# Start-up of the attention pipeline: Q/K/V products of the first two images issued together, with own PSUM banks for the Q/K products and a split shared between GpSimd and VectorE

A Trainium2 kernel in raw Bass, reviewed for correctness before it was run.

## The reference

~~~python
import numpy as np
import jax
import jax.numpy as jnp
def _softmax(x, axis=-1):
    return jax.nn.softmax(x, axis=axis)
def _gelu(x):
    return jax.nn.gelu(x, approximate=True)
def _silu(x):
    return jax.nn.silu(x)
def _sigmoid(x):
    return jax.nn.sigmoid(x)
def _layernorm(x, axis=-1, eps=1e-05):
    m = jnp.mean(x, axis=axis, keepdims=True)
    v = jnp.var(x, axis=axis, keepdims=True)
    return (x - m) / jnp.sqrt(v + eps)
def _scatter_add(tgt, idx, src, axis=0):
    return tgt.at[idx].add(src)
def _segment_sum(src, seg, n):
    return jax.ops.segment_sum(src, seg, n)
kernel_name = 'mk_conv_seq_d2_conv_nchw512_r4_beae93'
def setup_inputs(seed: int=0):
    np.random.seed(seed)
    _w = jnp.asarray
    def _rec_inputs():
        import jax
        import jax.numpy as jnp
        _gk = jax.random.key(seed)
        x = 7.22e-05 + 1 * jax.random.normal(jax.random.fold_in(_gk, 1), (16, 128, 32, 32), jnp.float32)
        return x
    x = _rec_inputs()
    def _L0_conv_setup():
        import jax, jax.numpy as jnp
        import numpy as np
        NUM_HEADS = 8
        NUM_GROUPS = 32
        EPS = 1e-05
        RESCALE = 1.0
        def _group_norm(x, w, b):
            B, C, L = x.shape
            g = x.reshape(B, NUM_GROUPS, C // NUM_GROUPS * L)
            mu = jnp.mean(g, axis=-1, keepdims=True)
            var = jnp.var(g, axis=-1, keepdims=True)
            g = (g - mu) * jax.lax.rsqrt(var + EPS)
            return g.reshape(B, C, L) * w[None, :, None] + b[None, :, None]
        key = jax.random.key(seed)
        ks = jax.random.split(key, 7)
        b, c, h, w = (16, 128, 32, 32)
        return {'x': jax.random.normal(ks[0], (b, c, h, w), jnp.float32), 'norm_w': jax.random.normal(ks[1], (c,), jnp.float32), 'norm_b': jax.random.normal(ks[2], (c,), jnp.float32), 'qkv_w': jax.random.normal(ks[3], (3 * c, c), jnp.float32) * c ** (-0.5), 'qkv_b': jax.random.normal(ks[4], (3 * c,), jnp.float32) * 0.02, 'proj_w': jax.random.normal(ks[5], (c, c), jnp.float32) * c ** (-0.5), 'proj_b': jax.random.normal(ks[6], (c,), jnp.float32) * 0.02}
    _L0_conv_all = _L0_conv_setup()
    _L0_conv_in = {k: v for k, v in _L0_conv_all.items() if k in ('norm_w', 'norm_b', 'qkv_w', 'qkv_b', 'proj_w', 'proj_b')}
    del _L0_conv_all
    def _L1_conv_setup():
        import jax, jax.numpy as jnp
        import numpy as np
        EPS = 1e-08
        def rmsnorm2d(x, weight):
            rms = jnp.mean(jnp.square(x), axis=1, keepdims=True)
            return x * jax.lax.rsqrt(rms + EPS) * weight
        def conv1x1(x, w, b):
            y = jnp.einsum('bchw,oc->bohw', x, w)
            return y + b[None, :, None, None]
        dim, exp = (128, 4)
        hidden = dim * exp
        key = jax.random.key(seed)
        ks = jax.random.split(key, 8)
        s = 1.0 / np.sqrt(dim)
        sh = 1.0 / np.sqrt(hidden)
        return {'x': jax.random.normal(ks[0], (16, dim, 16, 16), dtype=jnp.float32), 'norm1_w': jnp.ones((1, dim, 1, 1), dtype=jnp.float32), 'conv_w': jax.random.uniform(ks[1], (dim, dim), jnp.float32, -s, s), 'conv_b': jax.random.uniform(ks[2], (dim,), jnp.float32, -s, s), 'norm2_w': jnp.ones((1, dim, 1, 1), dtype=jnp.float32), 'ffn_w1': jax.random.uniform(ks[3], (hidden, dim), jnp.float32, -s, s), 'ffn_b1': jax.random.uniform(ks[4], (hidden,), jnp.float32, -s, s), 'ffn_w2': jax.random.uniform(ks[5], (dim, hidden), jnp.float32, -sh, sh), 'ffn_b2': jax.random.uniform(ks[6], (dim,), jnp.float32, -sh, sh)}
    _L1_conv_all = _L1_conv_setup()
    _L1_conv_in = {k: v for k, v in _L1_conv_all.items() if k in ('norm1_w', 'conv_w', 'conv_b', 'norm2_w', 'ffn_w1', 'ffn_b1', 'ffn_w2', 'ffn_b2')}
    del _L1_conv_all
    return {'x': x, 'L0_conv_norm_w': _L0_conv_in['norm_w'], 'L0_conv_norm_b': _L0_conv_in['norm_b'], 'L0_conv_qkv_w': _L0_conv_in['qkv_w'], 'L0_conv_qkv_b': _L0_conv_in['qkv_b'], 'L0_conv_proj_w': _L0_conv_in['proj_w'], 'L0_conv_proj_b': _L0_conv_in['proj_b'], 'L1_conv_norm1_w': _L1_conv_in['norm1_w'], 'L1_conv_conv_w': _L1_conv_in['conv_w'], 'L1_conv_conv_b': _L1_conv_in['conv_b'], 'L1_conv_norm2_w': _L1_conv_in['norm2_w'], 'L1_conv_ffn_w1': _L1_conv_in['ffn_w1'], 'L1_conv_ffn_b1': _L1_conv_in['ffn_b1'], 'L1_conv_ffn_w2': _L1_conv_in['ffn_w2'], 'L1_conv_ffn_b2': _L1_conv_in['ffn_b2']}
def reference(x, L0_conv_norm_w, L0_conv_norm_b, L0_conv_qkv_w, L0_conv_qkv_b, L0_conv_proj_w, L0_conv_proj_b, L1_conv_norm1_w, L1_conv_conv_w, L1_conv_conv_b, L1_conv_norm2_w, L1_conv_ffn_w1, L1_conv_ffn_b1, L1_conv_ffn_w2, L1_conv_ffn_b2):
    import jax
    import jax.numpy as jnp
    def _L0_conv_ref(x, norm_w, norm_b, qkv_w, qkv_b, proj_w, proj_b):
        import jax, jax.numpy as jnp
        import numpy as np
        NUM_HEADS = 8
        NUM_GROUPS = 32
        EPS = 1e-05
        RESCALE = 1.0
        def _group_norm(x, w, b):
            B, C, L = x.shape
            g = x.reshape(B, NUM_GROUPS, C // NUM_GROUPS * L)
            mu = jnp.mean(g, axis=-1, keepdims=True)
            var = jnp.var(g, axis=-1, keepdims=True)
            g = (g - mu) * jax.lax.rsqrt(var + EPS)
            return g.reshape(B, C, L) * w[None, :, None] + b[None, :, None]
        b, c, hh, ww = x.shape
        L = hh * ww
        H = NUM_HEADS
        ch = c // H
        xr = x.reshape(b, c, L)
        hid = _group_norm(xr, norm_w, norm_b)
        qkv = jnp.einsum('oc,bcl->bol', qkv_w, hid) + qkv_b[None, :, None]
        qkv = qkv.reshape(b, H, 3, ch, L)
        q, k, v = (qkv[:, :, 0], qkv[:, :, 1], qkv[:, :, 2])
        scale = 1.0 / ch ** 0.25
        weight = jnp.einsum('bhct,bhcs->bhts', q * scale, k * scale)
        weight = jax.nn.softmax(weight.astype(jnp.float32), axis=-1).astype(weight.dtype)
        a = jnp.einsum('bhts,bhcs->bhct', weight, v)
        h = a.reshape(b, c, L)
        h = jnp.einsum('oc,bcl->bol', proj_w, h) + proj_b[None, :, None]
        h = h.reshape(b, c, hh, ww)
        return (x + h) / RESCALE
    def _L1_conv_ref(x, norm1_w, conv_w, conv_b, norm2_w, ffn_w1, ffn_b1, ffn_w2, ffn_b2):
        import jax, jax.numpy as jnp
        import numpy as np
        EPS = 1e-08
        def rmsnorm2d(x, weight):
            rms = jnp.mean(jnp.square(x), axis=1, keepdims=True)
            return x * jax.lax.rsqrt(rms + EPS) * weight
        def conv1x1(x, w, b):
            y = jnp.einsum('bchw,oc->bohw', x, w)
            return y + b[None, :, None, None]
        gelu = lambda t: jax.nn.gelu(t, approximate=False)
        h = gelu(rmsnorm2d(x, norm1_w))
        x = x + conv1x1(h, conv_w, conv_b)
        h = rmsnorm2d(x, norm2_w)
        h = gelu(conv1x1(h, ffn_w1, ffn_b1))
        x = x + conv1x1(h, ffn_w2, ffn_b2)
        return x
    def _gn(v, G=32, eps=1e-05):
        B_, C_, H_, W_ = v.shape
        g = v.reshape(B_, G, C_ // G, H_, W_)
        m = jnp.mean(g, axis=(2, 3, 4), keepdims=True)
        s = jnp.var(g, axis=(2, 3, 4), keepdims=True)
        return ((g - m) / jnp.sqrt(s + eps)).reshape(v.shape)
    def _ln_c(v, eps=1e-06):
        m = jnp.mean(v, axis=1, keepdims=True)
        s = jnp.var(v, axis=1, keepdims=True)
        return (v - m) / jnp.sqrt(s + eps)
    def _ln_t(v, eps=1e-05):
        m = jnp.mean(v, axis=-1, keepdims=True)
        s = jnp.var(v, axis=-1, keepdims=True)
        return (v - m) / jnp.sqrt(s + eps)
    def _to_tokens(v):
        B_, C_, H_, W_ = v.shape
        return v.reshape(B_, C_, H_ * W_).transpose(0, 2, 1)
    def _from_tokens(t, like):
        B_, C_, H_, W_ = like.shape
        return t.transpose(0, 2, 1).reshape(B_, C_, H_, W_)
    x = _L0_conv_ref(x, L0_conv_norm_w, L0_conv_norm_b, L0_conv_qkv_w, L0_conv_qkv_b, L0_conv_proj_w, L0_conv_proj_b)
    x = _L1_conv_ref(x, L1_conv_norm1_w, L1_conv_conv_w, L1_conv_conv_b, L1_conv_norm2_w, L1_conv_ffn_w1, L1_conv_ffn_b1, L1_conv_ffn_w2, L1_conv_ffn_b2)
    return x
_drawn_inputs = setup_inputs
def setup_inputs(seed=0):
    import zlib
    import numpy as np
    out = dict(_drawn_inputs(seed))
    spreads = {'L1_conv_norm1_w': (1.0, 0.2), 'L1_conv_norm2_w': (1.0, 0.553)}
    factors = {'L0_conv_qkv_b': 4.004,
     'L0_conv_proj_b': 3.537,
     'L1_conv_ffn_b1': 4.39,
     'L1_conv_ffn_b2': 3.014}
    for name, (base, spread) in spreads.items():
        noise = np.random.default_rng([zlib.crc32(name.encode()), seed]).standard_normal(out[name].shape)
        drawn = base * np.exp(spread * noise) if base else spread * noise
        out[name] = jnp.asarray(drawn.astype(out[name].dtype))
    for name, factor in factors.items():
        out[name] = (out[name] * factor).astype(out[name].dtype)
    return out
~~~

## The kernel before

This version passed the check below.

Parts that the change does not touch are left out, as marked.

~~~python
import concourse.bass as bass
from concourse import mybir
from contextlib import ExitStack
IMAGES, C, PIXELS = 16, 128, 1024
HEADS, GROUPS, HIDDEN = 8, 32, 512
CH = C // HEADS
HALF = 512
NT = PIXELS // HALF
NK = PIXELS // 128
UNIT_HEADS = 4
UNITS = IMAGES * HEADS // UNIT_HEADS
STEPS = NT * NK
RING = 4
ROWS = 64
MAX_ROW = ROWS - 2
LEAD = 13
BANKS = 3
TILES = 4 * STEPS
GN_EPS, RMS_EPS = 1e-5, 1e-8
STACK_DMAS, ROW_DMAS, HEAD_DMAS, WEIGHT_DMAS = 12, 8, 8, 6
SCALE = 1.0 / CH ** 0.5
HB = HIDDEN // 128
CONV, FIRST = 2, 4
EARLY_X = 3
QUARTER = 256
LAST_K, GROUP_MEAN, VALUES, GROUP_VAR, PROJ = (0, 1), (0, 3), ((0, 5), (0, 9)), (0, 7), ((0, 13), (1, 1))
QK_STEPS = (5, 9, 13)
SIDE_STEPS = ((1, 3, 5, 7, 9, 13), (1, 5, 9, 13))
LAST_PROJ = (0, 15)
(NORM_W, NORM_B, Q_B, K_B, PROJ_B, RMS1_W, CONV_B, RMS2_W, FFN_B2, V_B, FFN_B1) = range(11)
PARAMS = FFN_B1 + HB
def at_least(eng, sem, value):
    if isinstance(value, int) and value <= 0:
        return
    eng.wait_ge(sem, value)
def settled(eng, sem, value):
    eng.wait_ge(sem, value)
def held(eng, value):
    if not is_number(value):
        eng.compute_val(value)
    return value
def is_number(v):
    return isinstance(v, int)
def score_head(k):
    return 2 * (k // 2) + 1 - k % 2
def proj_step(b, t):
    return LAST_PROJ if t == 1 and b == IMAGES else PROJ[t]
def images_until(b):
    return min(b + 1, IMAGES) if is_number(b) else b + 1
def is_first(b):
    return is_number(b) and b == 0
def has_image(b):
    return not is_number(b) or 0 <= b < IMAGES
def has_unit(u):
    return not is_number(u) or 0 <= u < UNITS
def one(b):
    return slice(b, b + 1) if is_number(b) else bass.ds(b, 1)
def early(c):
    return is_number(c) and c < 2 - FIRST
def norms(c):
    return has_image(c + CONV) or has_image(c + FIRST)
def build(nc, d):
    fp32, fp32r = mybir.dt.float32, mybir.dt.float32r
    ALU, ACT, AX = mybir.AluOpType, mybir.ActivationFunctionType, mybir.AxisListType
    with ExitStack() as ctx:
        def sb(name, shape, dt=fp32):
            return ctx.enter_context(nc.sbuf_tensor(name, shape, dt))
        def sem(name):
            return ctx.enter_context(nc.semaphore(name))
# ... lines 70 to 97 left out
        wconv_high, wconv_low = sb("wconv_high", [128, C], fp32r), sb("wconv_low", [128, C], fp32r)
        w1_high, w1_low = q_high[:, 0:HIDDEN], q_low[:, 0:HIDDEN]
        square1, square2, normed2 = k_full[:, :], hid[:, :], q_full[:, :]
        normed1, act1 = k_high[:, :].bitcast(fp32), k_low[:, :].bitcast(fp32)
        act1_high, act1_low, normed2_high, normed2_low = (
            q_stack[:, place, i, :, :, :].rearrange("p a b f -> p (a b f)") for place in range(2) for i in range(2))
        old_values = values[:, 0, :, :, :].rearrange("p k h i -> p (k h i)")
        inv_rms1, sums = old_values[:, 0:PIXELS], old_values[:, PIXELS:PIXELS + HALF]
        inv_rms2, w12, result = raw[:, :], inv_den[:, :], attn[:, :]
        def act2(t, m):
            return probs[:, HB * t + m, :]
        averager = sb("averager", [128, 32])
        rms_in, rms_out, mean_eps, eps, neg_halves = (sb(name, [128, 16]) for name in (
            "rms_in", "rms_out", "mean_eps", "eps", "neg_halves"))
        psum = ctx.enter_context(nc.psum_tensor("psum", [128, 8, HALF], fp32))
        acc, misc = psum[:, 6, :], psum[:, 7, :]
        HIDDEN_BANKS, CONV_BANKS, SUMS_BANK, OUT_BANK = (0, 1, 2, 7), (3, 4), 5, 6
        def steps_of(part):
            return {None: range(STEPS), 0: range(2), 1: range(2, 7), 2: range(7, 13), 3: range(13, STEPS)}[part]
        def fills(b):
            return is_number(b) and b == -2
        def qk_bank(c, n):
            return psum[:, n, :] if c == 0 else misc
        weights_in, x_in = sem("weights_in"), [sem(f"x_in{n}") for n in range(EARLY_X)]
        x_rest_in = sem("x_rest_in")
        setup_done, stacks_set = sem("setup_done"), sem("stacks_set")
        stack_in, rows_in = sem("stack_in"), sem("rows_in")
        heads_in, inv_out, inv_in = sem("heads_in"), sem("inv_out"), sem("inv_in")
        stats_ready, gn_stats, gn_mean, gn_mix, gn_group, gn_var = (
            sem("stats_ready"), sem("gn_stats"), sem("gn_mean"), sem("gn_mix"), sem("gn_group"), sem("gn_var"))
        gn_scaled = sem("gn_scaled")
        hid_ready, qk_ready, qk_full, qk_high, split_done = (
            sem("hid_ready"), sem("qk_ready"), sem("qk_full"), sem("qk_high"), sem("split_done"))
        v_ready, v_full = sem("v_ready"), sem("v_full")
        max_ready, max_taken, neg_max_ready, high_ready, parts_ready, rows_ready = (
            sem("max_ready"), sem("max_taken"), sem("neg_max_ready"), sem("high_ready"), sem("parts_ready"),
            sem("rows_ready"))
        scores_ready, probs_ready, pv_done, acc_taken = (
# ... lines 136 to 150 left out
        conv_ready, conv_taken, hidden_ready, act2_ready, ffn_ready, result_ready, result_out = (
            sem("conv_ready"), sem("conv_taken"), sem("hidden_ready"), sem("act2_ready"), sem("ffn_ready"),
            sem("result_ready"), sem("result_out"))
        def run(eng, slot, refine, activate=lambda c: None):
            def image(b, parity):
                for half in range(2):
                    slot(b, parity, half)
# ... lines 158 to 190 left out
        def _(sp):
            def load_x(b, signal):
                sp.dma_start(x[:, b, :], d["x"][b]).then_inc(signal, 16)
            def stack(c, half):
                at_least(sp, stack_in, (2 * c + half) * (16 * STACK_DMAS))
                for ready, count, pieces in (
# ... lines 197 to 200 left out
                    for dst, n, part in pieces:
                        for j in range(2):
# ... lines 203 to 206 left out
                            else:
                                to = q_stack[at:at + CH, place, :, :, :, :].rearrange("r p c t i -> r p (c t i)")
                            sp.dma_start(to.bitcast(fp32), part[lines, :].bitcast(fp32)).then_inc(stack_in, 16)
            def maximum_rows(v, t):
                sp.wait_ge(rows_ready, NT * v + t + 1)
# ... lines 212 to 219 left out
            def heads(half):
                for g in range(UNIT_HEADS):
                    h = UNIT_HEADS * half + g
                    rows = slice(CH * h, CH * h + CH)
                    sp.dma_start(attn[rows, :], raw[32 * g:32 * g + CH, :]).then_inc(heads_in, 16)
                    sp.dma_start(den[rows, :], raw[32 * g + CH:32 * g + CH + 1, :].rearrange(
                        "o (k f) -> o k f", k=CH)).then_inc(heads_in, 16)
            def slot(b, parity, half, part=None):
                u = b * 2 + half
                if has_unit(u - 1) and part in (None, 0):
# ... lines 230 to 237 left out
                if half == 0 and has_image(b - 1) and part in (None, 1):
                    sp.wait_ge(inv_ready, b)
                    at_least(sp, proj_ready, (b - 1) * NT)
                    sp.dma_start(d["inv"].rearrange("h (k f) -> (h k) f", k=CH), inv[:, :]).then_inc(inv_out, 16)
                    sp.wait_ge(inv_out, b * 16)
                    for h in range(HEADS):
                        sp.dma_start(inv_den[CH * h:CH * h + CH, :],
                                     d["inv"][h:h + 1, :].broadcast_to([CH, PIXELS])).then_inc(inv_in, 16)
                if has_image(b + 1):
                    at_least(sp, scores_ready, u * TILES)
# ... lines 248 to 253 left out
            def load_ffn_weights(c):
                if c == -FIRST:
                    sp.dma_start(wconv[:, :], d["wconv"]).then_inc(ffn_weights_in, 16)
                else:
                    sp.wait_ge(attn_ready, IMAGES)
                    sp.dma_start(w12, d["w12"]).then_inc(ffn_weights_in, 16)
            def refine(c):
# ... lines 261 to 287 left out
        def _(pool):
            def maximum_parts(v, t):
# ... lines 290 to 294 left out
                nc.gpsimd.tensor_tensor(out=parts[:, :, 1, :], in0=neg_max[:, :, :], in1=parts[:, :, 0, :].bitcast(fp32),
                                        op=ALU.subtract).then_inc(parts_ready, 1)
            def group_statistics(b):
                step = (b + 2) * 5
                pool.wait_ge(mean_taken, b + 3)
                nc.gpsimd.tensor_tensor(out=g_dev, in0=mean_var[:, 0:1], in1=g_mean,
                                        op=ALU.subtract).then_inc(gn_step, 1)
                pool.wait_ge(gn_step, step + 1)
                nc.gpsimd.tensor_tensor(out=g_square, in0=g_dev, in1=g_dev, op=ALU.mult).then_inc(gn_step, 1)
                pool.wait_ge(gn_step, step + 2)
                nc.gpsimd.tensor_tensor(out=g_mix, in0=g_square, in1=mean_var[:, 1:2], op=ALU.add).then_inc(gn_mix, 1)
            def scale_and_shift(b):
                step = (b + 2) * 5
                pool.wait_ge(gn_var, b + 3)
                nc.gpsimd.tensor_tensor(out=g_rstd, in0=g_var, in1=neg_half, op=ALU.pow).then_inc(gn_step, 1)
                pool.wait_ge(gn_step, step + 3)
                at_least(pool, hid_ready, b + 2)
                nc.gpsimd.tensor_tensor(out=g_scale, in0=g_rstd, in1=params[:, NORM_W:NORM_W + 1],
                                        op=ALU.mult).then_inc(gn_step, 1)
                pool.wait_ge(gn_step, step + 4)
                nc.gpsimd.tensor_tensor(out=g_tmp, in0=g_mean, in1=g_scale, op=ALU.mult).then_inc(gn_step, 1)
                pool.wait_ge(gn_step, step + 5)
                nc.gpsimd.tensor_tensor(out=g_shift, in0=params[:, NORM_B:NORM_B + 1], in1=g_tmp,
                                        op=ALU.subtract).then_inc(gn_scaled, 1)
                pool.wait_ge(gn_scaled, b + 3)
                at_least(pool, v_ready, (b + 2) * 2)
                nc.gpsimd.tensor_scalar(hid[:, :], image_of_x(b + 2), g_scale, g_shift,
                                        op0=ALU.mult, op1=ALU.add).then_inc(hid_ready, 1)
            def split(full, high, low, c, n):
                pool.wait_ge(qk_full, 4 * c + 2 * n + 2)
                at_least(pool, stack_in, c * (2 * 16 * STACK_DMAS))
                nc.gpsimd.tensor_copy(high[:, :], full[:, :]).then_inc(qk_high, 1)
                pool.wait_ge(qk_high, 2 * c + n + 1)
                nc.gpsimd.tensor_tensor(out=low[:, :], in0=full[:, :], in1=high[:, :].bitcast(fp32),
                                        op=ALU.subtract).then_inc(split_done, 1)
            def add_projection(b, t):
                pool.wait_ge(proj_taken, b * NT + (t + 1))
                half_image = image_of_x(b, HALF * t, HALF)
                nc.gpsimd.tensor_tensor(out=half_image, in0=attn[:, HALF * t:HALF * t + HALF],
                                        in1=half_image, op=ALU.add).then_inc(added, 1)
            def slot(b, parity, half, part=None):
                u = b * 2 + half
                if half == 0 and has_image(b + 1):
                    split(k_full, k_high, k_low, b + 1, 1)
                if half == 1 and has_image(b - 1) and part in (None, 0):
                    add_projection(b - 1, 1)
                if has_unit(u) and part in (None, 1):
                    maximum_parts(u, 1)
                if half == 0 and has_image(b + 2):
# ... lines 344 to 347 left out
                if half == 1 and has_image(b + 2):
                    split(q_full, q_high, q_low, b + 2, 0)
                if half == 0 and has_image(b - 1) and part in (None, 2):
                    pool.wait_ge(inv_in, b * (16 * HEADS))
                    pool.wait_ge(heads_in, b * (2 * 16 * HEAD_DMAS))
                    nc.gpsimd.tensor_tensor(out=attn[:, :], in0=attn[:, :], in1=inv_den[:, :],
                                            op=ALU.mult).then_inc(attn_ready, 1)
                if half == 0 and has_image(b - 1) and part in (None, 3):
                    add_projection(b - 1, 0)
                    if b == IMAGES:
                        add_projection(b - 1, 1)
            def refine(c):
# ... lines 360 to 370 left out
            nc.gpsimd.memset(neg_halves[:, :], -0.5).then_inc(ffn_setup, 1)
            nc.gpsimd.memset(eps[:, :], RMS_EPS).then_inc(ffn_setup, 1)
            run(pool, slot, refine)
        @block.tensor
        def _(pe):
            def values_of(c, part):
                if part == 0:
                    pe.wait_ge(hid_ready, c + 1)
                for k in range(4):
                    chunk = 4 * part + k
                    last = nc.tensor.matmul(misc[:, 128 * k:128 * k + 128], hid[:, 128 * chunk:128 * chunk + 128],
                                            wv[:, :], start=True, stop=True)
                last.then_inc(v_ready, 1)
            def qk_product(c, n):
                weight, t = ((wq, 0), (wq, 1), (wk, 0), (wk, 1))[n]
                if n > 0 and c > 0:
                    pe.wait_ge(qk_full, c * 4 + n)
                nc.tensor.matmul(qk_bank(c, n), weight[:, :], hid[:, HALF * t:HALF * t + HALF],
                                 start=True, stop=True).then_inc(qk_ready, 1)
            def side_jobs(b, parity, half, s):
                c = b + 2
                if (half, s) == LAST_K and has_image(b + 1):
                    qk_product(b + 1, 3)
                if (half, s) == GROUP_MEAN and (has_image(c) or has_image(b + 1)):
                    at_least(pe, qk_full, images_until(b + 1) * 4)
                if (half, s) == GROUP_MEAN and has_image(c):
                    pe.wait_ge(gn_stats, b + 3)
                    nc.tensor.matmul(misc[:, 0:1], group_mean[:, :], mean_var[:, 0:1],
                                     start=True, stop=True).then_inc(gn_mean, 1)
                if (half, s) == VALUES[0] and has_image(b + 1):
                    if has_image(c):
                        pe.wait_ge(mean_taken, b + 3)
                    values_of(b + 1, 0)
                if (half, s) == GROUP_VAR and has_image(c):
                    at_least(pe, mean_taken, b + 3)
                    at_least(pe, v_full, b * 2 + 3)
                    pe.wait_ge(gn_mix, b + 3)
                    nc.tensor.matmul(misc[:, 0:1], group_mean[:, :], g_mix, start=True, stop=True).then_inc(gn_group, 1)
                if (half, s) == VALUES[1] and has_image(b + 1):
                    if has_image(c):
                        pe.wait_ge(gn_var, b + 3)
                    pe.wait_ge(v_full, b * 2 + 3)
                    values_of(b + 1, 1)
                for t in range(NT):
                    if (half, s) == proj_step(b, t) and has_image(b - 1):
                        if t == 0:
                            at_least(pe, gn_var, images_until(b + 2))
                            at_least(pe, v_full, images_until(b + 1) * 2)
                            at_least(pe, proj_taken, (b - 1) * 2)
                            pe.wait_ge(attn_ready, b)
                        else:
                            pe.wait_ge(proj_taken, b * 2 - 1)
                        nc.tensor.matmul(misc, wp[:, :], attn[:, HALF * t:HALF * t + HALF],
                                         start=True, stop=True).then_inc(proj_ready, 1)
                if half == 1 and s in QK_STEPS and has_image(c):
                    n = QK_STEPS.index(s)
                    if n == 0:
                        pe.wait_ge(hid_ready, b + 3)
                        at_least(pe, gn_var, b + 3)
                        at_least(pe, v_full, images_until(b + 1) * 2)
                        at_least(pe, proj_taken, images_until(b - 1) * NT)
                    qk_product(c, n)
            def wait_for_bank(tile, freed):
                at_least(pe, freed, tile - BANKS + 1)
            def maximum_scores(u, s, k):
                unit, step = max_item(u, s)
                place = unit % RING
                if not has_unit(unit):
                    return
                j, key_half, p, chunk, tile = k % 2, k // 2, step % 2, step // 2, max_tile(u, s, k)
                used = slice(ROWS * j, ROWS * j + MAX_ROW)
                if step == 0 and k == 0:
                    pe.wait_ge(stack_in, unit * (16 * STACK_DMAS) + 16 * STACK_DMAS)
                wait_for_bank(tile, max_taken)
                nc.tensor.matmul(psum[:, BANKS + tile % BANKS, :],
                                 q_stack[used, place, p, chunk % 4, chunk // 4, :],
                                 k_stack[used, place, p, HALF * key_half:HALF * key_half + HALF],
                                 start=True, stop=True).then_inc(max_ready, 1)
            def scores(u, place, s, k):
# ... lines 450 to 454 left out
                wait_for_bank(tile, probs_ready)
                nc.tensor.matmul(psum[:, tile % BANKS, :], k_stack[used, place, p, 128 * chunk:128 * chunk + 128],
                                 q_stack[used, place, p, :, t, :],
                                 start=True, stop=True).then_inc(scores_ready, 1)
            def weigh_values(u, parity, half, s, lo, hi):
                chunk = s % NK
                if lo == 0:
# ... lines 462 to 464 left out
                    if s == 0 and half == 0:
                        pe.wait_ge(v_full, u + 2)
                for k in range(UNIT_HEADS):
                    g = score_head(k)
                    last = nc.tensor.matmul(acc[32 * g:32 * g + 32, lo:hi],
                                            values[:, parity, chunk, UNIT_HEADS * half + g, :],
                                            probs[:, (4 * s + k) % 8, lo:hi],
                                            start=(chunk == 0 and lo == 0), stop=(chunk == NK - 1),
                                            skip_group_check=True)
                if hi == HALF:
                    last.then_inc(pv_done, 1)
            def weigh_before(u, parity, half, s, lo, hi):
                if s == 0:
                    if has_unit(u - 1):
                        if half == 0:
                            weigh_values(u - 1, 1 - parity, 1, STEPS - 1, lo, hi)
                        else:
                            weigh_values(u - 1, parity, 0, STEPS - 1, lo, hi)
                elif has_unit(u):
                    weigh_values(u, parity, half, s - 1, lo, hi)
            def slot(b, parity, half, part=None):
                u = b * 2 + half
                for s in steps_of(part):
                    broken = s in SIDE_STEPS[half] or b == IMAGES and (half, s) == LAST_PROJ
                    middle = 2 if s % NK == 1 and not broken else 1
                    for k in range(4):
                        maximum_scores(u, s, k)
                        if has_unit(u):
                            scores(u, 2 * parity + half, s, k)
                        if k == 1 and broken:
                            side_jobs(b, parity, half, s)
                        if k == middle and not broken:
                            weigh_before(u, parity, half, s, 0, QUARTER)
                    weigh_before(u, parity, half, s, 0 if broken else QUARTER, HALF)
            def product(out, weights, high, low):
                w_high, w_low = weights
                nc.tensor.matmul(out, w_high, high, start=True, stop=False)
                nc.tensor.matmul(out, w_high, low, start=False, stop=False)
                return nc.tensor.matmul(out, w_low, high, start=False, stop=True)
            def convolve(c, t):
                if t == 0:
                    pe.wait_ge(act1_split, c + 1)
                at_least(pe, conv_taken, c * NT + (t - 1))
                half = slice(HALF * t, HALF * t + HALF)
                product(psum[:, CONV_BANKS[t], :], (wconv_high[:, :], wconv_low[:, :]),
                        act1_high[:, half], act1_low[:, half]).then_inc(conv_ready, 1)
            def hidden(c, t):
                half = slice(HALF * t, HALF * t + HALF)
                for m in range(HB):
# ... lines 514 to 516 left out
                    features = slice(128 * m, 128 * m + 128)
                    product(psum[:, HIDDEN_BANKS[m], :], (w1_high[:, features], w1_low[:, features]),
                            normed2_high[:, half], normed2_low[:, half]).then_inc(hidden_ready, 1)
            def down(c, t):
                at_least(pe, result_ready, c * NT + t)
                for m in range(HB):
                    pe.wait_ge(act2_ready, c * (NT * HB) + (t * HB + m + 1))
                    at = HIDDEN + 128 * m
                    mm = nc.tensor.matmul(psum[:, OUT_BANK, :], w12[:, at:at + 128], act2(t, m),
                                          start=(m == 0), stop=(m == HB - 1))
                mm.then_inc(ffn_ready, 1)
# ... lines 528 to 542 left out
            def refine(c):
# ... lines 544 to 548 left out
                if is_number(c) and c == 0:
                    pe.wait_ge(weights_split, 2)
                    pe.wait_ge(probs_ready, UNITS * TILES)
                    pe.wait_ge(acc_taken, UNITS * NT)
                    pe.wait_ge(proj_taken, IMAGES * NT)
                if has_image(c + CONV):
                    convolve(c + CONV, 0)
# ... lines 556 to 565 left out
            pe.wait_ge(setup_done, 3)
            nc.tensor.matmul(misc[:, 0:1], wp[:, :], params[:, V_B:V_B + 1], start=True, stop=True).then_inc(bias_ready, 1)
            pe.wait_ge(bias_taken, 1)
            run(pe, slot, refine)
        @block.scalar
        def _(act):
            def clear_acc(u, s):
                if s % NK == 1 and has_unit(u if s > 1 else u - 1):
                    t = 0 if s > 1 else 1
                    v = u if s > 1 else u - 1
                    act.wait_ge(pv_done, v * STEPS + NK * (t + 1))
                    at_least(act, heads_in, v * (16 * HEAD_DMAS))
                    nc.scalar.copy(raw[:, :].rearrange("p (c t i) -> p c t i", t=NT, i=128)[:, :, t, :],
                                   acc.rearrange("p (c i) -> p c i", i=128)).then_inc(acc_taken, 1)
            def take_qk(c, n):
                act.wait_ge(qk_ready, c * 4 + (n + 1))
                if n == 0:
                    at_least(act, split_done, c * 2)
                full, bias = ((q_full, Q_B), (k_full, K_B))[n // 2]
                nc.scalar.activation(full[:, HALF * (n % 2):HALF * (n % 2) + HALF], qk_bank(c, n), ACT.Identity,
                                     bias=params[:, bias:bias + 1]).then_inc(qk_full, 1)
            def side_jobs(b, parity, half, s):
                u = b * 2 + half
                if (half, s) == LAST_K and has_image(b + 1):
                    take_qk(b + 1, 3)
                if (half, s) == GROUP_MEAN and has_image(b + 2):
                    act.wait_ge(gn_mean, b + 3)
                    at_least(act, gn_scaled, b + 2)
                    nc.scalar.copy(g_mean, misc[:, 0:1]).then_inc(mean_taken, 1)
                if (half, s) == GROUP_VAR and has_image(b + 2):
                    act.wait_ge(gn_group, b + 3)
                    nc.scalar.activation(g_var, misc[:, 0:1], ACT.Identity, bias=gn_eps).then_inc(gn_var, 1)
                if (half, s) in VALUES and has_image(b + 1):
                    part = VALUES.index((half, s))
                    act.wait_ge(v_ready, b * 2 + 3 + part)
                    at_least(act, pv_done, u * STEPS)
                    nc.scalar.copy(values[:, 1 - parity, 4 * part:4 * part + 4, :, 0:CH],
                                   misc.rearrange("p (k h i) -> p k h i", k=4, i=CH)).then_inc(v_full, 1)
                for t in range(NT):
                    if (half, s) == proj_step(b, t) and has_image(b - 1):
                        act.wait_ge(proj_ready, (b - 1) * NT + (t + 1))
                        nc.scalar.activation(attn[:, HALF * t:HALF * t + HALF], misc, ACT.Identity,
                                             bias=out_bias[:, :]).then_inc(proj_taken, 1)
                if half == 1 and s in QK_STEPS and has_image(b + 2):
                    take_qk(b + 2, QK_STEPS.index(s))
            def slot(b, parity, half, part=None):
                u = b * 2 + half
                for s in steps_of(part):
                    clear_acc(u, s)
                    for k in range(UNIT_HEADS):
                        if has_unit(u):
                            tile = u * TILES + 4 * s + k
                            act.wait_ge(scores_ready, tile + 1)
                            if k == 0:
                                at_least(act, pv_done, u * STEPS + (s - 1))
                            nc.scalar.activation(probs[:, tile % 8, :], psum[:, tile % BANKS, :],
                                                 ACT.Exp, scale=SCALE).then_inc(probs_ready, 1)
                    side_jobs(b, parity, half, s)
            def gelu_hidden(c, t):
                for m in range(HB):
                    act.wait_ge(hidden_ready, c * (NT * HB) + (t * HB + m + 1))
                    if m == 0:
                        at_least(act, ffn_ready, c * NT + (t - 1))
                    nc.scalar.activation(act2(t, m), psum[:, HIDDEN_BANKS[m], :], ACT.Gelu,
                                         bias=params[:, FFN_B1 + m:FFN_B1 + m + 1]).then_inc(act2_ready, 1)
            def store(c):
# ... lines 632 to 640 left out
            def refine(c):
                if is_number(c) and -FIRST + 1 < c <= 0:
                    act.wait_ge(added, (c + FIRST + 1 if c < 0 else IMAGES) * NT)
                if has_image(c + FIRST) and not early(c):
                    at_least(act, sums_ready, c + FIRST)
# ... lines 646 to 658 left out
                if has_image(c + CONV - 1):
                    act.wait_ge(normed2_ready, c + CONV)
                    at_least(act, hidden_ready, (c + CONV - 1) * (NT * HB))
                    nc.scalar.copy(normed2_high, normed2).then_inc(normed2_rounded, 1)
            act.wait_ge(weights_in, 16 * WEIGHT_DMAS)
            act.wait_ge(setup_done, 3)
            run(act, slot, refine, activate)
            store(IMAGES - 1)
            act.wait_ge(result_out, 16 * IMAGES)
        @block.vector
        def _(dve):
# ... lines 670 to 679 left out
            def take_maxima(u, s):
# ... lines 681 to 683 left out
                if has_unit(unit):
                    for k in range(4):
                        j, key_half, p, chunk = k % 2, k // 2, step % 2, step // 2
                        dve.wait_ge(max_ready, max_tile(u, s, k) + 1)
                        if step % NK == 0 and k == 0:
                            at_least(dve, neg_max_ready, half_unit - 1)
                        nc.vector.tensor_reduce(maxes[:, chunk // 4, j, 4 * p + chunk % 4, key_half:key_half + 1],
                                                psum[:, BANKS + max_tile(u, s, k) % BANKS, :],
                                                axis=AX.X, op=ALU.max).then_inc(max_taken, 1)
                        if closes and k == 1:
                            close_half(half_unit - 1)
                elif closes:
                    close_half(half_unit - 1)
                if step % NK == 1 and has_unit((half_unit - 1) // NT):
                    turn_half(half_unit - 1)
            def statistics(c, t):
                if c < EARLY_X:
                    dve.wait_ge(x_in[c], 16)
                else:
                    dve.wait_ge(x_rest_in, 16 * (c - EARLY_X + 1))
                at_least(dve, gn_stats, c)
                nc.vector.bn_stats(stats[:, t, :], image_of_x(c, HALF * t, HALF)).then_inc(stats_ready, 1)
            def statistics_of_both(c):
                dve.wait_ge(stats_ready, 2 * c + 2)
                at_least(dve, gn_mix, c)
                nc.vector.memset(settle, 0.0)
                nc.vector.bn_aggr(mean_var[:, :], stats[:, :, :].rearrange("p a b -> p (a b)")).then_inc(gn_stats, 1)
            def side_jobs(b, parity, half, s):
                if half == 1 and has_image(b + 3):
                    if s in (1, 9):
                        statistics(b + 3, s // 9)
                    if s == 9:
                        statistics_of_both(b + 3)
                if half == 0 and fills(b) and s == 0:
                    statistics(0, 0)
                    statistics(0, 1)
                    statistics_of_both(0)
                    nc.vector.memset(k_stack[:, :, :, :].bitcast(fp32), 1.0).then_inc(stacks_set, 1)
                if half == 0 and s == 6 and has_image(b - 1):
                    dve.wait_ge(heads_in, b * (2 * 16 * HEAD_DMAS))
                    at_least(dve, inv_out, (b - 1) * 16)
                    nc.vector.reciprocal(inv[:, :], den[:, :]).then_inc(inv_ready, 1)
            def slot(b, parity, half, part=None):
                u = b * 2 + half
                for s in steps_of(part):
                    take_maxima(u, s)
                    side_jobs(b, parity, half, s)
            def split_weights(n, full, high, low):
                dve.wait_ge(ffn_weights_in, 16 * n)
                nc.vector.tensor_copy(high, full).then_inc(weights_rounded, 1)
                dve.wait_ge(weights_rounded, n)
                nc.vector.tensor_tensor(out=low, in0=full, in1=high.bitcast(fp32),
                                        op=ALU.subtract).then_inc(weights_split, 1)
            def convolved(c, t):
                dve.wait_ge(conv_ready, c * NT + (t + 1))
                half = image_of_x(c, HALF * t, HALF)
                nc.vector.scalar_tensor_tensor(out=half, in0=psum[:, CONV_BANKS[t], :], scalar=params[:, CONV_B:CONV_B + 1],
                                               in1=half, op0=ALU.add, op1=ALU.add).then_inc(conv_taken, 1)
            def activate(c):
                dve.wait_ge(act1_rounded, c + FIRST)
                nc.vector.tensor_tensor(out=act1_low, in0=act1, in1=act1_high.bitcast(fp32),
                                        op=ALU.subtract).then_inc(act1_split, 1)
            def refine(c):
                if early(c):
# ... lines 748 to 758 left out
                if norms(c):
                    dve.wait_ge(sums_ready, c + (FIRST + 1))
                    at_least(dve, rms_in_done, c * 64 + 64 * FIRST)
                    nc.vector.tensor_copy(sums, psum[:, SUMS_BANK, :]).then_inc(sums_taken, 1)
                if is_number(c) and c == -FIRST:
                    split_weights(1, wconv[:, :], wconv_high[:, :], wconv_low[:, :])
# ... lines 765 to 783 left out
                if has_image(c + CONV - 1):
                    dve.wait_ge(normed2_rounded, c + CONV)
                    nc.vector.tensor_tensor(out=normed2_low, in0=normed2, in1=normed2_high.bitcast(fp32),
                                            op=ALU.subtract).then_inc(normed2_split, 1)
                if has_image(c):
                    output_half(c, 1)
            def output_half(c, t):
# ... lines 791 to 793 left out
                nc.vector.scalar_tensor_tensor(out=result[:, HALF * t:HALF * t + HALF], in0=psum[:, OUT_BANK, :],
                                               scalar=params[:, FFN_B2:FFN_B2 + 1], in1=image_of_x(c, HALF * t, HALF),
                                               op0=ALU.add, op1=ALU.add).then_inc(result_ready, 1)
            nc.vector.memset(neg_half, -0.5).then_inc(setup_done, 1)
            nc.vector.memset(gn_eps, GN_EPS).then_inc(setup_done, 1)
            nc.vector.memset(values[:, :, :, :, :], 1.0).then_inc(setup_done, 1)
            dve.wait_ge(weights_in, 16 * WEIGHT_DMAS)
            dve.wait_ge(setup_done, 3)
# ... lines 802 to 804 left out
            dve.wait_ge(bias_taken, 1)
            nc.vector.memset(averager[:, :], 1.0 / C).then_inc(ffn_setup, 1)
            run(dve, slot, refine, activate)
def kernel(x, L0_conv_norm_w, L0_conv_norm_b, L0_conv_qkv_w, L0_conv_qkv_b, L0_conv_proj_w, L0_conv_proj_b,
# ... lines 809 to 842 left out
    d = {k: nc.dram_tensor(f"in_{k}", v.shape, fp32, kind="ExternalInput").ap() for k, v in arrays.items()}
    d["out"] = nc.dram_tensor("out", (IMAGES, C, PIXELS), fp32, kind="ExternalOutput").ap()
    d["inv"] = nc.dram_tensor("inv_den_rows", (HEADS, PIXELS), fp32, kind="Internal").ap()
    d["rms"] = nc.dram_tensor("inv_rms_rows", (2, PIXELS), fp32, kind="Internal").ap()
# ... lines 847 to 850 left out
~~~

## The change

The change shortens the fill of the image pipeline. For images 0 and 1 all four Q/K products and both value products are issued in one go at step (1, 2) of trips b = -2 and b = -1. The Q/K products go into PSUM banks that attention does not use yet, so they need not take turns in the `misc` bank at the usual side-job steps. For image 0 the low halves of the split are computed on VectorE while GpSimd only rounds, and steps whose side job has moved are no longer treated as broken.

~~~diff
--- before.py
+++ after.py
@@ -26,8 +26,10 @@
 LAST_K, GROUP_MEAN, VALUES, GROUP_VAR, PROJ = (0, 1), (0, 3), ((0, 5), (0, 9)), (0, 7), ((0, 13), (1, 1))
 QK_STEPS = (5, 9, 13)
 SIDE_STEPS = ((1, 3, 5, 7, 9, 13), (1, 5, 9, 13))
 LAST_PROJ = (0, 15)
+FIRST_BANKS = ((0, 1, 2, 3), (0, 1, 2, 6))
+PROLOGUE = len(FIRST_BANKS)
 (NORM_W, NORM_B, Q_B, K_B, PROJ_B, RMS1_W, CONV_B, RMS2_W, FFN_B2, V_B, FFN_B1) = range(11)
 PARAMS = FFN_B1 + HB
 def at_least(eng, sem, value):
     if isinstance(value, int) and value <= 0:
@@ -113,12 +115,12 @@
         acc, misc = psum[:, 6, :], psum[:, 7, :]
         HIDDEN_BANKS, CONV_BANKS, SUMS_BANK, OUT_BANK = (0, 1, 2, 7), (3, 4), 5, 6
         def steps_of(part):
             return {None: range(STEPS), 0: range(2), 1: range(2, 7), 2: range(7, 13), 3: range(13, STEPS)}[part]
-        def fills(b):
-            return is_number(b) and b == -2
         def qk_bank(c, n):
-            return psum[:, n, :] if c == 0 else misc
+            return psum[:, FIRST_BANKS[c][n], :] if c < PROLOGUE else misc
+        def prologue_image(b, half, s):
+            return b + 2 if half == 1 and s == 2 and 0 <= b + 2 < PROLOGUE else None
         weights_in, x_in = sem("weights_in"), [sem(f"x_in{n}") for n in range(EARLY_X)]
         x_rest_in = sem("x_rest_in")
         setup_done, stacks_set = sem("setup_done"), sem("stacks_set")
         stack_in, rows_in = sem("stack_in"), sem("rows_in")
@@ -323,8 +325,10 @@
             def split(full, high, low, c, n):
                 pool.wait_ge(qk_full, 4 * c + 2 * n + 2)
                 at_least(pool, stack_in, c * (2 * 16 * STACK_DMAS))
                 nc.gpsimd.tensor_copy(high[:, :], full[:, :]).then_inc(qk_high, 1)
+                if c == 0:
+                    return
                 pool.wait_ge(qk_high, 2 * c + n + 1)
                 nc.gpsimd.tensor_tensor(out=low[:, :], in0=full[:, :], in1=high[:, :].bitcast(fp32),
                                         op=ALU.subtract).then_inc(split_done, 1)
             def add_projection(b, t):
@@ -382,32 +386,32 @@
                                             wv[:, :], start=True, stop=True)
                 last.then_inc(v_ready, 1)
             def qk_product(c, n):
                 weight, t = ((wq, 0), (wq, 1), (wk, 0), (wk, 1))[n]
-                if n > 0 and c > 0:
+                if c >= PROLOGUE and n > 0:
                     pe.wait_ge(qk_full, c * 4 + n)
                 nc.tensor.matmul(qk_bank(c, n), weight[:, :], hid[:, HALF * t:HALF * t + HALF],
                                  start=True, stop=True).then_inc(qk_ready, 1)
             def side_jobs(b, parity, half, s):
                 c = b + 2
-                if (half, s) == LAST_K and has_image(b + 1):
+                if (half, s) == LAST_K and b + 1 >= PROLOGUE and has_image(b + 1):
                     qk_product(b + 1, 3)
                 if (half, s) == GROUP_MEAN and (has_image(c) or has_image(b + 1)):
                     at_least(pe, qk_full, images_until(b + 1) * 4)
                 if (half, s) == GROUP_MEAN and has_image(c):
                     pe.wait_ge(gn_stats, b + 3)
                     nc.tensor.matmul(misc[:, 0:1], group_mean[:, :], mean_var[:, 0:1],
                                      start=True, stop=True).then_inc(gn_mean, 1)
-                if (half, s) == VALUES[0] and has_image(b + 1):
+                if (half, s) == VALUES[0] and b + 1 >= PROLOGUE and has_image(b + 1):
                     if has_image(c):
                         pe.wait_ge(mean_taken, b + 3)
                     values_of(b + 1, 0)
                 if (half, s) == GROUP_VAR and has_image(c):
                     at_least(pe, mean_taken, b + 3)
                     at_least(pe, v_full, b * 2 + 3)
                     pe.wait_ge(gn_mix, b + 3)
                     nc.tensor.matmul(misc[:, 0:1], group_mean[:, :], g_mix, start=True, stop=True).then_inc(gn_group, 1)
-                if (half, s) == VALUES[1] and has_image(b + 1):
+                if (half, s) == VALUES[1] and b + 1 >= PROLOGUE and has_image(b + 1):
                     if has_image(c):
                         pe.wait_ge(gn_var, b + 3)
                     pe.wait_ge(v_full, b * 2 + 3)
                     values_of(b + 1, 1)
@@ -421,16 +425,28 @@
                         else:
                             pe.wait_ge(proj_taken, b * 2 - 1)
                         nc.tensor.matmul(misc, wp[:, :], attn[:, HALF * t:HALF * t + HALF],
                                          start=True, stop=True).then_inc(proj_ready, 1)
-                if half == 1 and s in QK_STEPS and has_image(c):
+                if prologue_image(b, half, s) is not None:
+                    pe.wait_ge(hid_ready, c + 1)
+                    at_least(pe, qk_full, c * 4)
+                    for n in range(4):
+                        qk_product(c, n)
+                    at_least(pe, gn_var, c + 1)
+                    values_of(c, 0)
+                    pe.wait_ge(v_full, c * 2 + 1)
+                    values_of(c, 1)
+                if half == 1 and s in QK_STEPS and c >= PROLOGUE and has_image(c):
                     n = QK_STEPS.index(s)
                     if n == 0:
                         pe.wait_ge(hid_ready, b + 3)
                         at_least(pe, gn_var, b + 3)
                         at_least(pe, v_full, images_until(b + 1) * 2)
                         at_least(pe, proj_taken, images_until(b - 1) * NT)
                     qk_product(c, n)
+            def has_job(b, half, s):
+                spared = {0: (LAST_K, *VALUES), -1: ((1, QK_STEPS[0]), (1, QK_STEPS[1]), (1, QK_STEPS[2]))}.get(b, ())
+                return s in SIDE_STEPS[half] and (half, s) not in spared
             def wait_for_bank(tile, freed):
                 at_least(pe, freed, tile - BANKS + 1)
             def maximum_scores(u, s, k):
                 unit, step = max_item(u, s)
@@ -484,15 +500,15 @@
                     weigh_values(u, parity, half, s - 1, lo, hi)
             def slot(b, parity, half, part=None):
                 u = b * 2 + half
                 for s in steps_of(part):
-                    broken = s in SIDE_STEPS[half] or b == IMAGES and (half, s) == LAST_PROJ
+                    broken = has_job(b, half, s) or b == IMAGES and (half, s) == LAST_PROJ
                     middle = 2 if s % NK == 1 and not broken else 1
                     for k in range(4):
                         maximum_scores(u, s, k)
                         if has_unit(u):
                             scores(u, 2 * parity + half, s, k)
-                        if k == 1 and broken:
+                        if k == 1 and (broken or b < 0):
                             side_jobs(b, parity, half, s)
                         if k == middle and not broken:
                             weigh_before(u, parity, half, s, 0, QUARTER)
                     weigh_before(u, parity, half, s, 0 if broken else QUARTER, HALF)
@@ -583,31 +599,37 @@
                     at_least(act, split_done, c * 2)
                 full, bias = ((q_full, Q_B), (k_full, K_B))[n // 2]
                 nc.scalar.activation(full[:, HALF * (n % 2):HALF * (n % 2) + HALF], qk_bank(c, n), ACT.Identity,
                                      bias=params[:, bias:bias + 1]).then_inc(qk_full, 1)
+            def take_values(c, part):
+                act.wait_ge(v_ready, c * 2 + (part + 1))
+                nc.scalar.copy(values[:, c % 2, 4 * part:4 * part + 4, :, 0:CH],
+                               misc.rearrange("p (k h i) -> p k h i", k=4, i=CH)).then_inc(v_full, 1)
             def side_jobs(b, parity, half, s):
                 u = b * 2 + half
-                if (half, s) == LAST_K and has_image(b + 1):
+                if prologue_image(b, half, s) is not None:
+                    for n in range(4):
+                        take_qk(b + 2, n)
+                    for part in range(2):
+                        take_values(b + 2, part)
+                if (half, s) == LAST_K and b + 1 >= PROLOGUE and has_image(b + 1):
                     take_qk(b + 1, 3)
                 if (half, s) == GROUP_MEAN and has_image(b + 2):
                     act.wait_ge(gn_mean, b + 3)
                     at_least(act, gn_scaled, b + 2)
                     nc.scalar.copy(g_mean, misc[:, 0:1]).then_inc(mean_taken, 1)
                 if (half, s) == GROUP_VAR and has_image(b + 2):
                     act.wait_ge(gn_group, b + 3)
                     nc.scalar.activation(g_var, misc[:, 0:1], ACT.Identity, bias=gn_eps).then_inc(gn_var, 1)
-                if (half, s) in VALUES and has_image(b + 1):
-                    part = VALUES.index((half, s))
-                    act.wait_ge(v_ready, b * 2 + 3 + part)
+                if (half, s) in VALUES and b + 1 >= PROLOGUE and has_image(b + 1):
                     at_least(act, pv_done, u * STEPS)
-                    nc.scalar.copy(values[:, 1 - parity, 4 * part:4 * part + 4, :, 0:CH],
-                                   misc.rearrange("p (k h i) -> p k h i", k=4, i=CH)).then_inc(v_full, 1)
+                    take_values(b + 1, VALUES.index((half, s)))
                 for t in range(NT):
                     if (half, s) == proj_step(b, t) and has_image(b - 1):
                         act.wait_ge(proj_ready, (b - 1) * NT + (t + 1))
                         nc.scalar.activation(attn[:, HALF * t:HALF * t + HALF], misc, ACT.Identity,
                                              bias=out_bias[:, :]).then_inc(proj_taken, 1)
-                if half == 1 and s in QK_STEPS and has_image(b + 2):
+                if half == 1 and s in QK_STEPS and b + 2 >= PROLOGUE and has_image(b + 2):
                     take_qk(b + 2, QK_STEPS.index(s))
             def slot(b, parity, half, part=None):
                 u = b * 2 + half
                 for s in steps_of(part):
@@ -707,15 +729,22 @@
                 dve.wait_ge(stats_ready, 2 * c + 2)
                 at_least(dve, gn_mix, c)
                 nc.vector.memset(settle, 0.0)
                 nc.vector.bn_aggr(mean_var[:, :], stats[:, :, :].rearrange("p a b -> p (a b)")).then_inc(gn_stats, 1)
+            def first_rests(n, full, high, low):
+                dve.wait_ge(qk_high, n + 1)
+                nc.vector.tensor_tensor(out=low[:, :], in0=full[:, :], in1=high[:, :].bitcast(fp32),
+                                        op=ALU.subtract).then_inc(split_done, 1)
             def side_jobs(b, parity, half, s):
                 if half == 1 and has_image(b + 3):
                     if s in (1, 9):
                         statistics(b + 3, s // 9)
                     if s == 9:
                         statistics_of_both(b + 3)
-                if half == 0 and fills(b) and s == 0:
+                if b == -2 and half == 1 and s == 15:
+                    first_rests(0, q_full, q_high, q_low)
+                    first_rests(1, k_full, k_high, k_low)
+                if half == 0 and b == -2 and s == 0:
                     statistics(0, 0)
                     statistics(0, 1)
                     statistics_of_both(0)
                     nc.vector.memset(k_stack[:, :, :, :].bitcast(fp32), 1.0).then_inc(stacks_set, 1)
~~~

## The check

The check is the build for the chip, then a run in the instruction-level simulator with its race detector on. The run must end, and the outputs must be finite and agree with the reference within bounds. The ways it can end:

A. it passes
B. a data race: two accesses to the same memory (SBUF, PSUM or DRAM) that nothing orders, a PSUM bank conflict among them
C. a semaphore race: a wait that different increments can meet, or an increment or clear that is not ordered with a wait and can change what the wait sees
D. deadlock or hang: instructions wait on each other for ever, whether the build finds the cycle, the simulator stops, or the run times out
E. NaN or inf turns up in an output or on the way
F. wrong values: finite, but they differ from the reference by more than the check allows
G. a read of memory that was never written or still holds another tile's data, or an access out of bounds
H. the build refuses the kernel: no space, an operand or instruction that the hardware rules do not allow, or a check of the builder such as low-precision accumulation
I. the chip stops the program with an error

## The review, before the run

**`misc` (bank 7), the riskiest place.** PE writes it for group mean, group variance, values, projection and Q/K from image 2 on. ScalarE reads it. Each PE write needs a wait that covers the previous ScalarE read.

Trip b = -2, step (1, 2), c = 0:
- PE waits `hid_ready` 1, issues four Q/K products into banks 0–3, waits `gn_var` 1 and runs `values_of(0, 0)`.
- PE then waits `v_full` 1 and runs `values_of(0, 1)`, which writes all of `misc`.
- ScalarE's `take_values(0, 1)` reads all 512 columns and raises `v_full` to 2.

The next PE write of `misc` is GROUP_MEAN at b = -1, step (0, 3):
- `at_least(pe, qk_full, images_until(b + 1) * 4)` is 4. It was reached before `v_full` became 1, so it adds nothing.
- `pe.wait_ge(gn_stats, b + 3)` is 2. VectorE raises it at b = -2, step (1, 9), after `x_in[1]`, `stats_ready` 4 and `gn_mix` 1. None of these depends on `take_values(0, 1)`.
- Between the two points PE has nothing else to wait on. `LAST_K`, `VALUES` and `QK_STEPS` are skipped for c < 2, and units below 0 have no scores, maxima or weighting.

So the matmul into `misc[:, 0:1]` for image 1 is not ordered after the copy of image 0's second value half. No PE wait for `v_full` 2 precedes it; the one at GROUP_VAR is `b * 2 + 3` = 1 and comes later. Column 0 is read and written, and the bank is shared on every quadrant. The Trainium skill's PSUM page says such a PE write against a ScalarE read is a collision that the hardware does not arbitrate.

The old order hid this. Values ran at (0, 5) and (0, 9), after that trip's group mean, and the later projection and Q/K waits covered `v_full`.

At b = 0 the same step is covered. Scores from tile 3 on wait `probs_ready`, which ScalarE raises after `take_values(1, 1)`. GROUP_VAR at b = -1 is covered by `mean_taken` 2.

**Banks 0, 1, 2, 6 for image 1.** Score tiles 0–2 have no bank wait. PE has waited `v_full` 3, raised after all four `take_qk(1, n)` in ScalarE order. Bank 6 is next written by `weigh_values` after the same wait. Bank 3 is avoided because maxima start at (1, 3). Safe.

**`split_done`, two producers.** VectorE gives 1 and 2 for image 0; GpSimd gives 3 onward. GpSimd's third increment needs `qk_full` 6, and ScalarE's `take_qk(1, 0)` waits `split_done` 2 first. The increments are ordered.

**`q_full`, `k_full`, highs and lows.** `first_rests` waits `qk_high` 1 and 2, which GpSimd raises after `qk_full` 2 and 4. Overwriting waits `split_done` 2, and GpSimd waits `stack_in` 384. Safe.

**Deadlock.** VectorE at b = -2, step (1, 15) needs GpSimd's K split at the top of b = -1. That needs only `qk_full` 4. `gn_stats` 2 is raised earlier, at s = 9. No cycle found.

**`hid`, `values`.** `hid` is rewritten only after `v_ready` reaches 2c. `c % 2` equals the old `1 - parity`, and the counts in `take_values` match the old ones. Safe.

**Unbroken steps at b = 0.** Steps 1 and 9 now split chunk 0 into two column halves. `start` is set only on the first; by the skill's PSUM rules it clears the written bits of the whole bank in that quadrant, so the second half overwrites. `pv_done` still rises once per step.

**Build.** `.get(b, ())` hashes a loop value, and `b + 1 >= PROLOGUE` compares one. Existing code already relies on `c < EARLY_X`, `c > 0` and `tile % BANKS`. The hash is the one new demand and is not proven by the shown lines.

**Numerics.** Same operations and dtypes; the low subtraction only changes engine.

Least trust: GROUP_MEAN at b = -1 against `take_values(0, 1)`.

A 7%, B 80%, C 2%, D 2%, E 0.5%, F 2%, G 0.5%, H 5%, I 1%.

Forecast: B

## The result

The version failed with a data race.

~~~text
PsumBankConflict: PSUM bank conflict (core 0): Activation READ(psum) and the earlier PE WRITE(psum) both use PSUM bank 7, partitions 0-31, and nothing orders them: the earlier instruction is PE instruction #16 and engine Activation is only synchronized with PE instructions through #15. Two engines may not access one 2048-byte PSUM bank within the same 32-partition quadrant at the same time, reads included and whether or not their bytes overlap (here partitions 0-127 on PE and 0-127 on Activation): the bank is one single-ported RAM per partition and the hardware does not arbitrate. On trn2 the NEFF runs to completion and NRT reports TRAINIUM_NC_ERROR_TYPE_PSUM_COLLISION (NRT_EXEC_COMPLETED_WITH_ERR, code 1004), a colliding read can return corrupted data and a colliding Activation or DVE write is mostly dropped; measured for every pairing of a PE write, an Activation read or write and a DVE read or write in one block, clean across quadrants and across banks. Order the two with a semaphore wait, or put them on different banks. (neuron-cc's scheduler fences such pairs, in a pass concourse does not run; Tile serializes the accesses to each PSUM bank.)
Prior Instruction I-3011 :  PE Matmult wait:S[gn_stats]>=2 out=[dt.float32@psum_set+3584:[[4096, 128], [1, 1]]] in=[dt.float32@mean_var_set:[[2, 128], [1, 1]], dt.float32@group_mean_set:[[128, 128], [1, 128]]] start_tensor_calc=True stop_tensor_calc=True tile_size=(128, 128) tile_position=(0, 0)  update:S[gn_mean]++1
Current Instruction I-17007 : ACT TensorCopy wait:S[v_ready]>=2 out=[dt.float32@values_set+1024:[[4096, 128], [32, 32], [1, 16]]] in=[dt.float32@psum_set+3584:[[4096, 128], [1, 512]]]  update:S[v_full]++1
~~~

## The repair

A later version passed the same check. Against the failing version:

~~~diff
--- before.py
+++ after.py
@@ -392,18 +392,19 @@
                 nc.tensor.matmul(qk_bank(c, n), weight[:, :], hid[:, HALF * t:HALF * t + HALF],
                                  start=True, stop=True).then_inc(qk_ready, 1)
             def side_jobs(b, parity, half, s):
                 c = b + 2
                 if (half, s) == LAST_K and b + 1 >= PROLOGUE and has_image(b + 1):
                     qk_product(b + 1, 3)
                 if (half, s) == GROUP_MEAN and (has_image(c) or has_image(b + 1)):
                     at_least(pe, qk_full, images_until(b + 1) * 4)
                 if (half, s) == GROUP_MEAN and has_image(c):
+                    at_least(pe, v_full, min(b + 2, PROLOGUE) * 2)
                     pe.wait_ge(gn_stats, b + 3)
                     nc.tensor.matmul(misc[:, 0:1], group_mean[:, :], mean_var[:, 0:1],
                                      start=True, stop=True).then_inc(gn_mean, 1)
                 if (half, s) == VALUES[0] and b + 1 >= PROLOGUE and has_image(b + 1):
                     if has_image(c):
                         pe.wait_ge(mean_taken, b + 3)
                     values_of(b + 1, 0)
                 if (half, s) == GROUP_VAR and has_image(c):
                     at_least(pe, mean_taken, b + 3)
~~~

## Why

**The fault.** The change moves the values of images 0 and 1 to step (1, 2) of trips -2 and -1. The next user of `misc` (bank 7) is now the group mean of the following trip, and its wait still guards a different read.

Order of events on PE in trip b = -2, c = 0:
- Step (1, 2) issues the four Q/K products, then `values_of(c, 0)`, then `pe.wait_ge(v_full, c * 2 + 1)`, then `values_of(c, 1)`. The last product raises `v_ready` to 2.
- ScalarE's `take_values(0, 1)` waits for `v_ready` 2, copies all 512 columns of `misc` and raises `v_full` to 2.

In trip b = -1, PE reaches GROUP_MEAN at step (0, 3):
- `at_least(pe, qk_full, images_until(b + 1) * 4)` asks for 4. ScalarE passed 4 before either values copy, so this says nothing about them.
- `pe.wait_ge(gn_stats, b + 3)` asks for 2. VectorE raises it in `statistics_of_both(1)`, behind its waits for `x_in[1]`, `gn_stats` 1, `stats_ready` 4 and `gn_mix` 1. None of these depends on `take_values(0, 1)`.
- The matmul then writes `misc[:, 0:1]`.

No PE wait covers `v_full` 2, so the write may meet the copy.

**The message fits by count.** In the printed code the PE matmuls up to this point are:
- one for the bias;
- one group mean and one group variance for image 0;
- four Q/K products;
- eight value products.

That makes 15, and the fifteenth raises `v_ready` to 2. The sixteenth is the group mean of image 1. This matches "only synchronized with PE instructions through #15", the wait `S[gn_stats]>=2` on the PE side and `S[v_ready]>=2` on the ScalarE side. The count assumes that the omitted lines issue no PE work before this point.

**Why the earlier version was ordered.** The old step order in a trip was last K product, group mean, values. From trip 0 on, the last reader of `misc` before the group mean was `take_qk(b + 1, 3)`, and the `qk_full` wait covers it. In trip -1 that product lay in bank 3; the last reader of `misc` was the `g_var` activation of image 0, which ScalarE runs before `take_qk(0, 3)`, so the same wait covers it. The values followed at (0, 5) and (0, 9). In trip -1 the Q/K product at (1, 5) then waited for `v_full` 2 through `at_least(pe, v_full, images_until(b + 1) * 2)`. For the prologue images the change put the values last before the group mean and left its wait on `qk_full`.

**The repair** is one line, `at_least(pe, v_full, min(b + 2, PROLOGUE) * 2)`, placed before the group-mean matmul.
- At b = -2 it asks for 0 and is skipped.
- At b = -1 it asks for 2, which only the completion of `take_values(0, 1)` can supply. The read of `misc` is therefore over before the write starts.
- At b = 0 it asks for 4. By the printed code that order already held: score tiles from 3 on wait for `probs_ready`, which ScalarE raises only after `take_values(1, 1)`.
- From b = 1 on, 4 was reached long before.

This cures the fault, because it creates the missing order instead of hiding the pair from the checker. It closes no cycle in the printed code: `take_values(0, 1)` itself waits for `v_ready` 2, and that count and those of the ScalarE side jobs before it in this trip come from earlier PE instructions. The later version passed the same check.

The bank table `FIRST_BANKS`, the split shared with VectorE and `has_job` are unchanged by the repair and had no part in this fault.

**Not settled.** The tool reports a missing order. It does not show that the write and the copy overlap in time, or that any value came out wrong. A repair that acts only at b = -1 was not run.

## On a chip

It can do harm: the Trainium skill's PSUM page says a PE write and a ScalarE read in one bank and quadrant are not arbitrated, end with status 1004, and mostly give the reader wrong data. The collision would strike when the group-mean matmul overlaps the copy; if the matmul ran wholly first, the copy would silently take the group mean as column 0. Whether `gn_stats` reaches 2 early enough for either is not shown.

## The review in hindsight

The review named the fault and chose the right letter. The deciding step was to list the users of `misc` in their new order and ask which wait before the group mean covers the last reader. It put numbers in: `qk_full` 4 is reached before `v_full` 1, and `gn_stats` 2 comes from a VectorE chain that never touches `take_values(0, 1)`.

It then checked that nothing else stops PE between (1, 2) of trip -2 and (0, 3) of trip -1, and separated this trip from b = 0, where score waits already give the order. It also saw that the GROUP_VAR wait asks only for 1 and comes too late to help the group mean.

Its remaining doubt, that `.get(b, ())` might be refused at build because it hashes a loop value, is closed by the run: the kernel was built and reached the simulator's race detector.

## What to carry to other kernels

When jobs that share one PSUM bank are moved, write down the new sequence of the bank's users. For each write, check that a wait covers the read that now comes just before it. A wait left over from the old order may name a counter that is already met, as `qk_full` 4 was here. Check the first trips separately, because waits that give the order in later trips, such as the score waits at b = 0 here, may not exist yet.
